# A change to a kernel

A Trainium2 kernel in raw Bass. Each change is traced through the code before it is run; then its result is given, and at the end why.

## The inputs

The reference program's inputs, by name, type and shape:

~~~text
L0_attn_hidden_states: float32 [1, 1024, 256]
L0_attn_q_proj_w: float32 [3072, 256]
L0_attn_kv_a_proj_w: float32 [128, 256]
L0_attn_kv_a_ln_w: float32 [64]
L0_attn_kv_b_proj_w: float32 [4096, 64]
L0_attn_o_proj_w: float32 [256, 2048]
L0_ffn_router_weight: float32 [64, 256]
L0_ffn_gate_up_proj: float32 [64, 256, 192]
L0_ffn_down_proj: float32 [64, 96, 256]
L1_attn_w_f: float32 [256, 256]
L1_attn_w_i: float32 [256, 256]
L1_attn_w_v: float32 [256, 256]
L1_attn_w_q: float32 [256, 256]
L1_attn_w_ro: float32 [256, 256]
L1_attn_w_aux: float32 [256, 256]
L1_attn_w_up: float32 [256, 256]
L1_attn_w_gate: float32 [256, 256]
L1_attn_w_down: float32 [256, 256]
L1_attn_init_state: float32 [256]
L1_ffn_router_w: float32 [256, 8]
L1_ffn_w1: float32 [8, 256, 1024]
L1_ffn_w2: float32 [8, 512, 256]
L1_ffn_w_gate: float32 [256, 1024]
L1_ffn_w_up: float32 [256, 1024]
L1_ffn_w_down: float32 [1024, 256]
~~~

## The kernel

This version passes the check below. Parts that the changes do not touch are left out, as marked.

~~~python
import concourse.bass as bass
from concourse import mybir
from contextlib import ExitStack
P = 128
T, HID = 1024, 256
TILES = T // P
HC = HID // P
HEADS, NOPE, ROPE, VDIM, RANK = 16, 128, 64, 128, 64
QDIM = NOPE + ROPE
PAIRS = HEADS // 2
LN_EPS, RMS_EPS = 1e-5, 1e-6
BANK = 512
MASKED = -1e30
# ... lines 14 to 23 stand in the diff
                                 mybir.dt.int32, mybir.dt.uint32)
    ALU, ACT, AX = mybir.AluOpType, mybir.ActivationFunctionType, mybir.AxisListType
    ctx = ExitStack()
    with ctx:
        def sb(name, shape, dt=f32):
            return ctx.enter_context(nc.sbuf_tensor(name, shape, dt))
        def sem(name):
            return ctx.enter_context(nc.semaphore(name))
        def carve(area):
            at = [0]
# ... lines 34 to 46 left out
        area2 = sb("area2", [P, 4 * HC * T])
        area3 = sb("area3", [P, 8192])
        area4 = sb("area4", [P, 6144])
        cutA2, cutA3, cutB4 = carve(area2), carve(area3), carve(area4)
        cutB3, cutC2, cutC3, cutD3, cutD4 = (carve(a) for a in (area3, area2, area3, area3, area4))
        ident = sb("ident", [P, P])
        ident_bf = sb("ident_bf", [P, P], bf16)
# ... lines 54 to 95 stand in the diff
        ones_bf = sb("ones_bf", [P, P], bf16)
        iota_e = sb("iota_e", [P, E0])
        spare = cutB4(TILES, TOP0)
# ... lines 99 to 106 left out
        place = cutB4(E0)
# ... lines 108 to 113 left out
        send_i = sb("send_i", [P, TILES, TOP0], i32)
# ... lines 115 to 129 left out
        forget, igate, value, lgate, state, zq, readout, local = (cutC3(2, HC, P) for _ in range(8))
# ... lines 131 to 137 stand in the diff
        last_rows = area1[:, 0:TILES * TOP1 * HID].rearrange("p (t k n) -> p t k n", t=TILES, k=TOP1)
# ... lines 139 to 143 left out
        shw_hi, shw_lo = (k[:].rearrange("p (u m c n) -> p u m c n", u=2, m=2, c=HC) for k in (kT_hi, kT_lo))
        hs = cutD3(SC, BANK)
        cutE3 = carve(area3[:, TILES * HID + HC * T:])
# ... lines 147 to 153 stand in the diff
        lg1 = sb("lg1", [P, TILES, E1])
# ... lines 155 to 175 left out
        xe_d = nc.dram_tensor("xe_d", (SLOTS + T * TOP0, HID), f32).ap()
        ye_d = nc.dram_tensor("ye_d", (SLOTS, HID), f32).ap()
        banks = [ctx.enter_context(nc.psum_tensor(f"scores{u}", [P, 2 * BANK], f32)) for u in range(2)]
# ... lines 179 to 203 stand in the diff
        block = ctx.enter_context(nc.Block())
        zeroed, ld_router0, x1T_psd, x1T_done, logits_done, logits_read, chosen_done, place_done, place_read, send_done = (
            sem(n) for n in ("zeroed", "ld_router0", "x1T_psd", "x1T_done", "logits_done", "logits_read", "chosen_done",
                             "place_done", "place_read", "send_done"))
        sent = [sem(f"sent0_{u}") for u in range(2)]
# ... lines 209 to 229 left out
        (xdT_ps, xdT_done, f1_ready, sgd_done, hd_done, hdT_ps, hdT_done, yd_ps, yd_done, final_step, result_done) = (
            sem(n) for n in ("xdT_ps", "xdT_done", "f1_ready", "sgd_done", "hd_done", "hdT_ps", "hdT_done", "yd_ps",
                             "yd_done", "final_step", "result_done"))
        last_in = [sem(f"last_in{t}") for t in range(TILES)]
        st_out = [sem(f"st_out{u}") for u in range(2)]
# ... lines 235 to 241 stand in the diff
            def link(ins):
# ... lines 243 to 256 left out
        def before(n, end):
            return not isinstance(n, int) or n < end
# ... lines 259 to 265 left out
        def past(n, first):
            return not isinstance(n, int) or n >= first
        def hold(eng, signal, value):
            eng.wait_ge(signal, value)
            eng.sem_inc(passed, 1)
        def rank2(t):
# ... lines 272 to 299 stand in the diff
            sp.dma_start(wkv_a[:], wkv_aT.rearrange("(c p) n -> p c n", p=P)).then_inc(ld_kv, 16)
            sp.dma_start(wkb[:], wkv_b.rearrange("(h a p) r -> a p h r", a=2, p=P)[0]).then_inc(ld_head[0], 16)
            sp.dma_start(lnw[:], bass.AP(kv_ln.tensor, 0, [[0, P], [1, RANK]])).then_inc(ld_head[1], 16)
            wq_v = wq.rearrange("(h d) n -> d h n", d=QDIM)
            wr_v = wq_ropeT.rearrange("(c p) (h r) -> p c h r", p=P, h=HEADS)
            wv_v = wkv_b.rearrange("(h a p) r -> a p h r", a=2, p=P)[1]
            wo_v = woT.rearrange("(h p) n -> p h n", p=P)
# ... lines 307 to 313 stand in the diff
            sp.dma_start(x_in[:], x.rearrange("(t p) n -> p t n", p=P)).then_inc(ld_x, 16)
            with sp.Fori(1, PAIRS) as j:
                for u in range(2):
                    sp.wait_ge(wvo_ps, 2 * j - 1 + u)
# ... lines 318 to 333 stand in the diff
            dn_v = down0.rearrange("e i n -> i e n")
            xe_v = xe_d[0:SLOTS, :].rearrange("(e p) n -> p e n", p=P)
            def load_weights(e, u):
# ... lines 337 to 339 left out
                sp.dma_start(dn_w[:, u:u + 2, :], dn_v[:, bass.ds(e, 2), :]).then_inc(ld_dn[u // 2], 16)
            def load_rows(e, u):
                if past(e, RING):
# ... lines 343 to 348 stand in the diff
# ... lines 349 to 393 left out
        def _(pool):
# ... lines 395 to 399 left out
            pool.affine_select(out=ident[:], in_=ident[:], compare_op=ALU.not_equal, fill=1.0, base=0,
# ... lines 401 to 407 stand in the diff
# ... lines 408 to 422 left out
# ... lines 423 to 476 stand in the diff
                        pool.wait_ge(combined, t - 1)
                    pool.sem_inc(passed, 1)
                    pool.tensor_copy(fetch_now[:, u, :], fetch_flat[:, bass.ds(t * TOP0, TOP0)]).then_inc(gath_idx, 1)
# ... lines 480 to 487 left out
            part = 6
# ... lines 489 to 517 left out
        def _(act):
# ... lines 519 to 532 left out
            with act.Fori(1, PAIRS) as j:
                weff_copy(2 * j, 0)
                q_copy(2 * j - 1, 1)
# ... lines 536 to 591 stand in the diff
# ... lines 592 to 711 left out
        def _(dve):
# ... lines 713 to 716 left out
            def split_weff(h, u, i):
# ... lines 718 to 721 left out
                dve.tensor_copy(weff_hi[:, u], weff[:, u]).then_inc(dve_w, 1)
                dve.wait_ge(dve_w, h + 1)
                dve.tensor_tensor(weff_lo[:, u], weff[:, u], weff_hi[:, u].bitcast(f32),
# ... lines 725 to 731 stand in the diff
            dve.wait_ge(dve_step, 1)
            dve.tensor_scalar(ms[:], ms[:], 1.0 / RANK, RMS_EPS, ALU.mult, ALU.add).then_inc(dve_step, 1)
            split_weff(0, 0, 0)
            split_weff(1, 1, 0)
            dve.tensor_copy(keys[:, :, RANK:], kv_ps[:, :, RANK:]).then_inc(keys_done, 1)
            dve.wait_ge(dve_step, 3)
            dve.wait_ge(ld_head[1], 16 + 64)
# ... lines 739 to 746 stand in the diff
            dve.tensor_tensor(kT_lo[:], banks[1][:], kT_hi[:].bitcast(f32), ALU.subtract).then_inc(k_split, 1)
            wvo_copy(0)
            with dve.Fori(1, PAIRS) as j:
# ... lines 750 to 772 stand in the diff
                dve.bn_aggr(mv[:, s, :], stats[:]).then_inc(dve_ln, 1)
                dve.wait_ge(dve_ln, 2 * k + 2)
                dve.tensor_scalar(mv[:, s, 1:2], mv[:, s, 1:2], eps, None, ALU.add).then_inc(var_done, 1)
            def normalise(k, src, dst, s=0):
                dve.wait_ge(rstd_done, k + 1)
                return dve.tensor_scalar(dst, src, mv[:, s, 0:1], rstd[:, s:s + 1], ALU.subtract, ALU.mult)
# ... lines 779 to 792 stand in the diff
            def read_logits(t):
                dve.wait_ge(logits_done, t + 1)
                dve.tensor_copy(logits, logits_ps).then_inc(logits_read, 1)
            def choose(t):
                link = chain(dve, route_step, 13 * t)
                dve.wait_ge(logits_read, t + 1)
                link(dve.max(top_v[:, t, :], logits))
                link(dve.max_index(top_i[:, t, :], top_v[:, t, :], logits))
                link(dve.match_replace(left, top_v[:, t, :], logits, -3e38))
                link(dve.tensor_tensor(chosen[:, t, :], logits, left, ALU.not_equal))
                if t + 1 < TILES:
                    link(dve.tensor_tensor(chosen_before[:, t + 1, :], chosen_before[:, t, :], chosen[:, t, :], ALU.add))
                else:
                    dve.sem_inc(route_step, 1)
                dve.tensor_copy(top_f[:, t, :], top_i[:, t, :]).then_inc(chosen_done, 1)
            def assign(t):
                link = chain(dve, route_step, 13 * t + 5)
                dve.wait_ge(place_read, t + 1)
                dve.wait_ge(chosen_done, t + 1)
                shape = [P, TOP0, E0]
                dve.wait_ge(consts0, 4)
                link(dve.tensor_tensor(onehot, iota_e[:].unsqueeze(1).broadcast_to(shape),
                                       top_f[:, t, :].unsqueeze(2).broadcast_to(shape), ALU.is_equal))
                link(dve.tensor_tensor(placed, onehot, place.unsqueeze(1).broadcast_to(shape), ALU.mult))
                yield
                link(dve.tensor_reduce(place8[:, t, :], placed, AX.X, ALU.add))
                dve.tensor_scalar(valid[:, t, :], place8[:, t, :], float(CAP), None, ALU.is_lt)
                link(dve.tensor_scalar(slot_t[:], place8[:, t, :], float(CAP - 1), None, ALU.min))
                link(dve.scalar_tensor_tensor(slot[:, t, :], top_f[:, t, :], float(CAP), slot_t[:], ALU.mult, ALU.add))
                link(dve.tensor_tensor(slot_t[:], slot[:, t, :], spare[:, t, :], ALU.subtract))
                link(dve.tensor_tensor(slot_t[:], slot_t[:], valid[:, t, :], ALU.mult))
# ... lines 824 to 876 stand in the diff
            dve.tensor_tensor(weight[:], top_v, top_v[:, :, 0:1].broadcast_to(shape), ALU.subtract).then_inc(exp0, 1)
# ... lines 878 to 953 left out
            def finish_mix(t, u):
                normalise(rank3(t), y[:], x1_flat[:, bass.ds(t * HID, HID)], 1).then_inc(x3_done, 1)
            weight_flat = weight[:].rearrange("p t k -> p (t k)")
# ... lines 957 to 963 stand in the diff
# ... lines 964 to 982 left out
            def split_x3(b):
                for c in range(HC):
                    part = slice(b * BANK, (b + 1) * BANK)
# ... lines 986 to 1100 left out
        def _(pe):
            def product3(out_ap, lhs, rhs, start, stop):
                (lh, ll), (rh, rl) = lhs, rhs
                pe.matmul(out_ap, lh, rh, start=start, stop=False)
                pe.matmul(out_ap, lh, rl, start=False, stop=False)
                return pe.matmul(out_ap, ll, rh, start=False, stop=stop)
# ... lines 1107 to 1113 left out
            def absorb(h, u, i):
# ... lines 1115 to 1117 left out
                for c in range(HC):
                    last = pe.matmul(pT[u][:, c * RANK:(c + 1) * RANK], wq_h[:, u, c * P:(c + 1) * P],
                                     wkb[:, bass.ds(h, 1), :], start=True, stop=True)
# ... lines 1121 to 1127 stand in the diff
                if not (isinstance(h, int) and h < 2):
                    pe.wait_ge(qT_done, h - 1)
# ... lines 1130 to 1150 left out
                project_q(2 * j, 0)
# ... lines 1152 to 1203 stand in the diff
            def route(t):
                pe.wait_ge(ld_router0, 16)
                pe.wait_ge(x1T_done, t + 1)
                for c in range(HC):
                    last = pe.matmul(logits_ps, x1T[:, c, :], router0[:, c, :], start=c == 0, stop=c == HC - 1)
                last.then_inc(logits_done, 1)
            def count_places(t):
# ... lines 1211 to 1259 stand in the diff
            count_places(TILES - 1)
# ... lines 1261 to 1309 left out
            def project(t, u, part):
                bank = rec_ps[u][part]
# ... lines 1312 to 1495 left out
~~~

## The check

Each version is built for the chip and then run in the instruction-level simulator with its race detector on. The run must end, and the outputs must be finite and agree with the reference within bounds. A version can fail by a data race, a semaphore race, a deadlock, NaN or inf, wrong values, a read of memory that it has not written, or a refusal by the build. The simulator fills memory that was never written with NaN and refuses most reads of bytes that still belong to an earlier tile.

## Change 1, to the kernel above

~~~diff
--- before.py
+++ after.py
@@ -14,10 +14,12 @@
 E0, TOP0, CAP, I0 = 64, 8, 128, 96
 SLOTS = E0 * CAP
 E1, TOP1, I1, SH = 8, 2, 512, 1024
-ACT_ROUNDS = 2
-FREE = 3
+QUAD = 4
+SETS = HEADS // QUAD
+GROUPS = TILES * SETS
+ROWS_KEPT = 10
 BLOCKS = T * TOP1 // P + E1 - 1
-ZEROINGS = SLOTS // T + -(-BLOCKS * P // T)
+ZEROINGS = SLOTS // T + -(-BLOCKS * P // (T // 2))
 def build(nc, x, xT, wq, wq_ropeT, wkv_aT, kv_ln, wkv_b, woT, router0T, gate_up0, down0, w_in, init_state,
           w_mix, router1, w1, w2, sh_gate, sh_up, sh_down, out):
     f32, f32r, bf16, i32, u32 = (mybir.dt.float32, mybir.dt.float32r, mybir.dt.bfloat16,
@@ -54,42 +56,47 @@
         causal = sb("causal", [P, P], bf16)
         minus_half = sb("minus_half", [P, TILES])
         x_in = cutA2(TILES, HID)
+        prob_rows = [area2[:, 2048 + 1024 * m:3072 + 1024 * m] for m in range(6)] + [
+            area4[:, 1024 + 1024 * m:2048 + 1024 * m] for m in range(ROWS_KEPT - 6)]
         xT_in = cutA2(HC, T)
+        sq = cutA2(TILES, RANK)
+        keys = cutA2(TILES, P)
         xT_hi = sb("xT_hi", [P, HC, T], f32r)
         xT_lo = sb("xT_lo", [P, HC, T], f32r)
         wkv_a = cutA3(HC, P)
         lnw = sb("lnw", [P, RANK])
         wkb = cutA3(HEADS, RANK)
         wq_h = cutA3(2, HID)
-        wv_h = cutA3(2, RANK)
+        wv_h = cutA3(2, 2, RANK)
         wo_h = cutA3(2, HID)
         weff = cutA3(2, HC, P)
         weff_hi = sb("weff_hi", [P, 2, HC, P], f32r)
         weff_lo = sb("weff_lo", [P, 2, HC, P], f32r)
-        wvo = cutA3(PAIRS * HID)
+        wvo = cutA3(HEADS * HID)
         qT = area1
         q_hi = sb("q_hi", [P, 2, P], f32r)
         q_lo = sb("q_lo", [P, 2, P], f32r)
-        sq = cutA3(TILES, RANK)
+        q_his = [q_hi[:]] + [weff_hi[:, u] for u in range(2)]
+        q_los = [q_lo[:]] + [weff_lo[:, u] for u in range(2)]
         ms = sb("ms", [P, TILES])
         rms = sb("rms", [P, TILES])
-        keys = cutA3(TILES, P)
-        latent = cutA3(TILES, RANK + 1)
+        latent = xT_hi[:, 1].rearrange("p (t r) -> p t r", t=TILES)
         kT_hi = sb("kT_hi", [P, T], f32r)
         kT_lo = sb("kT_lo", [P, T], f32r)
         neg_max = sb("neg_max", [P, 2])
-        probs = cutA2(2, T)
-        probsT = cutA2(2, T)
-        rsum = sb("rsum", [P, 2])
-        ctx_n = sb("ctx_n", [P, P])
-        ctxT = sb("ctxT", [P, P])
+        pT_hi = [xT_hi[:, 0, u * BANK:(u + 1) * BANK] for u in range(2)]
+        pT_lo = [xT_lo[:, 0, u * BANK:(u + 1) * BANK] for u in range(2)]
+        rsum = sb("rsum", [P, 3, QUAD])
+        rinv = sb("rinv", [P, 3, QUAD])
         y = sb("y", [P, HID])
+        sgd = sb("sgd", [P, 2, BANK])
+        ctxT = sgd
         zeros_bf = sb("zeros_bf", [P, HID], bf16)
         stats = sb("stats", [P, 6])
         mv = sb("mv", [P, 2, 2])
         rstd = sb("rstd", [P, 2])
         x1 = sb("x1", [P, TILES, HID])
-        zero_rows = area4[:, 6144 - 2 * T:]
+        zero_rows = area4[:, 6144 - T:]
         cutB4b = carve(area4[:, 1024:])
         router0 = sb("router0", [P, HC, E0])
         earlier = sb("earlier", [P, P], bf16)
@@ -131,7 +138,6 @@
         x2T = cutC3(2, HC, P)
         y_even, y_odd = cutC3(HID), cutC3(HID)
         init2 = sb("init2", [P, HC])
-        send_now = sb("send_now", [P, 2], i32)
         fetch_now = sb("fetch_now", [P, 2, TOP0], i32)
         w1_s = area1
         w2_s = area2
@@ -147,7 +153,6 @@
         xd, xdT = cutE3(2, HID), cutE3(2, HC, P)
         hd, hdT = cutE3(BANK), cutE3(2, BANK)
         yd = hs[:, SC - 1, :].rearrange("p (u n) -> p u n", u=2)
-        sgd = sb("sgd", [P, 2, BANK])
         router1_s = sb("router1_s", [P, HC, E1])
         iota_b = sb("iota_b", [P, BLOCKS])
         iota_r = sb("iota_r", [P, TILES])
@@ -179,25 +184,24 @@
         pT = [ctx.enter_context(nc.psum_tensor(f"probsT_ps{u}", [P, BANK], f32)) for u in range(2)]
         misc = ctx.enter_context(nc.psum_tensor("misc_ps", [P, BANK], f32))
         acc = ctx.enter_context(nc.psum_tensor("acc_ps", [P, BANK], f32))
-        CW = RANK + 1
-        ctx_ps = misc[:, 0:CW]
-        x1T_ps = pT[1][:, 0:HID]
-        place_ps = pT[1][:, 0:E0]
-        logits_ps = pT[1][:, 0:E0]
+        ctx_ps = misc
+        out_ps = acc[:, 0:HID]
+        x1T_ps = acc[:, HID:2 * HID]
+        place_ps = acc[:, HID:HID + E0]
+        logits_ps = acc[:, HID:HID + E0]
         half = [banks[u][:, b * BANK:(b + 1) * BANK] for u in range(2) for b in range(2)]
         ld_x, ld_xT, ld_kv = (sem(n) for n in ("ld_x", "ld_xT", "ld_kv"))
         ld_head = [sem(f"ld_head{u}") for u in range(2)]
         consts, made = sem("consts"), sem("made")
-        x_split, kv_ready, sq_done, keys_done, kT_ps, k_split = (
-            sem(n) for n in ("x_split", "kv_ready", "sq_done", "keys_done", "kT_ps", "k_split"))
+        x_split, kv_ready, sq_done, keys_done, kT_ps, k_split, lat_split = (
+            sem(n) for n in ("x_split", "kv_ready", "sq_done", "keys_done", "kT_ps", "k_split", "lat_split"))
         weff_ps, weff_f32, weff_split, wvo_ps, wvo_done, qT_ps, qT_done = (
             sem(n) for n in ("weff_ps", "weff_f32", "weff_split", "wvo_ps", "wvo_done", "qT_ps", "qT_done"))
         q_half, q_split, scores_ready, max_ready, probs_ready = (
             sem(n) for n in ("q_half", "q_split", "scores_ready", "max_ready", "probs_ready"))
-        pT_ps = [sem(f"pT_ps{c}") for c in range(2)]
-        pT_done = [sem(f"pT_done{c}") for c in range(2)]
-        ctx_ready, rsum_done, ctx_normed, ctxT_psd, ctxT_done, acc_ready, acc_read = (
-            sem(n) for n in ("ctx_ready", "rsum_done", "ctx_normed", "ctxT_psd", "ctxT_done", "acc_ready", "acc_read"))
+        pT_ps, hi_done, lo_done, ctx_step, ctx_copied, rinv_done, out_ready, out_read = (
+            sem(n) for n in ("pT_ps", "hi_done", "lo_done", "ctx_step", "ctx_copied", "rinv_done", "out_ready",
+                             "out_read"))
         dve_w, dve_ln = sem("dve_w"), sem("dve_ln")
         dve_step, var_done, rstd_done, x1_done, stored = (
             sem(n) for n in ("dve_step", "var_done", "rstd_done", "x1_done", "stored"))
@@ -235,7 +239,6 @@
         rec_ps = [[half[0], half[1], half[2]], [half[3], pT[0], pT[1]]]
         passed = sem("passed")
         shw_half, shw_split, x3T_half, x3T_split = (sem(n) for n in ("shw_half", "shw_split", "x3T_half", "x3T_split"))
-        send_idx = sem("send_idx")
         x1_flat = x1[:].rearrange("p t n -> p (t n)")
         def chain(eng, signal, base=0):
             count = [0]
@@ -272,28 +275,24 @@
             return TILES + (t if isinstance(t, int) and t < 2 else 2 * t - 2)
         def rank3(t):
             return TILES + (2 * t + 3 if not isinstance(t, int) or t < TILES - 2 else TILES + t)
-        def nth(qt, h):
-            return qt * HEADS + h
-        def chunks(qt):
-            return 1 if qt < 4 else 2
-        def ctxT_ps(qt):
-            return pT[chunks(qt) - 1][:, 0:P]
-        def route_at(qt):
-            return PAIRS - 1 if qt < TILES - 1 else FREE
-        def pairs_of(eng, body, qt):
-            if qt == TILES - 1:
-                for j in range(PAIRS):
-                    body(j)
-                return
-            for j in range(FREE):
-                body(j)
-            with eng.Fori(FREE, PAIRS - 1) as j:
-                body(j)
-            body(PAIRS - 1)
-        def ahead(qt, j, u):
-            if isinstance(j, int) and j == PAIRS - 1:
-                return None if qt == TILES - 1 else (qt + 1, u, nth(qt + 1, u))
-            return qt, 2 * j + 2 + u, nth(qt, 2 * j + 2 + u)
+        def tile_of(G):
+            return G // SETS
+        def blocks_to(G):
+            q, g = divmod(G, SETS)
+            return SETS * q * (q + 1) // 2 + g * (q + 1)
+        def steps_at(G, place):
+            if not 0 <= G < GROUPS:
+                return []
+            n = tile_of(G) + 1
+            return [k for k in range(n + 1) if k * 8 // (n + 1) == place]
+        def row_of(n):
+            return prob_rows[n % ROWS_KEPT]
+        def stat_of(n):
+            return n // QUAD % 3, n % QUAD
+        def head_slots(body):
+            for G in range(GROUPS + 2):
+                for i in range(QUAD):
+                    body(G, i, QUAD * G + i)
         @block.sync
         def _(sp):
             sp.dma_start(xT_in[:], xT.rearrange("(c p) t -> p c t", p=P)).then_inc(ld_xT, 16)
@@ -307,7 +306,7 @@
             def load_head(h, u):
                 sp.dma_start(wq_h[:, u, :], wq_v[0:P, h, :]).then_inc(ld_head[u], 16)
                 sp.dma_start(weff[:, u, :, RANK:], wr_v[:, :, h, :]).then_inc(ld_head[u], 16)
-                sp.dma_start(wv_h[:, u, :], wv_v[:, h, :]).then_inc(ld_head[u], 16)
+                sp.dma_start(wv_h[:, u], wv_v[:, h, :].unsqueeze(1).broadcast_to([P, 2, RANK])).then_inc(ld_head[u], 16)
                 sp.dma_start(wo_h[:, u, :], wo_v[:, h, :]).then_inc(ld_head[u], 16)
             load_head(0, 0)
             load_head(1, 1)
@@ -318,16 +317,16 @@
                     sp.wait_ge(weff_split, 2 * j - 1 + u)
                     for dst, src in ((wq_h[:, u, :], wq_v[0:P, bass.ds(2 * j + u, 1), :]),
                                      (weff[:, u, :, RANK:], wr_v[:, :, bass.ds(2 * j + u, 1), :]),
-                                     (wv_h[:, u, :], wv_v[:, bass.ds(2 * j + u, 1), :]),
+                                     (wv_h[:, u], wv_v[:, bass.ds(2 * j + u, 1), :].broadcast_to([P, 2, RANK])),
                                      (wo_h[:, u, :], wo_v[:, bass.ds(2 * j + u, 1), :])):
                         sp.dma_start(dst, src).then_inc(ld_head[u], 16)
             sp.dma_start(router0[:], router0T.rearrange("(c p) e -> p c e", p=P)).then_inc(ld_router0, 16)
             sp.wait_ge(consts0, 1)
             for b in range(SLOTS // T):
-                sp.dma_start(xe_d[b * T:(b + 1) * T, :].rearrange("(p a) n -> p (a n)", p=P),
-                             zero_rows[:]).then_inc(zeroed, 16)
-            for b in range(0, BLOCKS * P, T):
-                n = min(T, BLOCKS * P - b)
+                sp.dma_start(xe_d[b * T:(b + 1) * T, :].rearrange("(p b a) n -> p b (a n)", p=P, b=2),
+                             zero_rows[:].unsqueeze(1).broadcast_to([P, 2, T])).then_inc(zeroed, 16)
+            for b in range(0, BLOCKS * P, T // 2):
+                n = min(T // 2, BLOCKS * P - b)
                 sp.dma_start(xd_d[b:b + n, :].rearrange("(p a) n -> p (a n)", p=P),
                              zero_rows[:, 0:n * HID // P]).then_inc(zeroed, 16)
             gu_v = gate_up0.rearrange("e (c p) f -> p e c f", p=P)
@@ -343,6 +342,7 @@
                     sp.wait_ge(xeT_ps, e + 2 - RING)
                 sp.dma_start(xe[:, u:u + 2, :], xe_v[:, bass.ds(e, 2), :]).then_inc(ld_xe[u // 2], 16)
             sp.wait_ge(zeroed, 16 * ZEROINGS)
+            sp.wait_ge(pT_ps, blocks_to(GROUPS))
             for e in range(0, RING, 2):
                 load_weights(e, e)
             sp.wait_ge(x1_done, TILES)
@@ -401,7 +401,6 @@
                                pattern=[[-1, P]], channel_multiplier=1).then_inc(made, 1)
             pool.affine_select(out=causal[:], in_=causal[:], compare_op=ALU.is_ge, fill=MASKED, base=0,
                                pattern=[[-1, P]], channel_multiplier=1).then_inc(made, 1)
-            pool.memset(latent[:, :, RANK:], 1.0)
             pool.wait_ge(made, 6)
             pool.tensor_copy(ident_bf[:], ident[:]).then_inc(consts, 1)
             pool.memset(zero_rows[:], 0.0).then_inc(consts0, 1)
@@ -423,54 +422,37 @@
             pool.memset(cb1[:, 0, :], 0.0).then_inc(consts1, 1)
             pool.wait_ge(dve_step, 2)
             pool.tensor_tensor(rms[:], ms[:], minus_half[:], ALU.pow).then_inc(dve_step, 1)
-            def split_q(qt, h, u, n):
-                if qt < ACT_ROUNDS:
-                    if past(n, 2):
-                        pool.wait_ge(scores_ready, n - 1)
-                    pool.sem_inc(passed, 1)
-                    pool.tensor_copy(q_hi[:, u, :], qT[:, bass.ds(h * T + qt * P, P)]).then_inc(q_half, 1)
-                hold(pool, q_half, n + 1)
-                pool.tensor_tensor(q_lo[:, u, :], qT[:, bass.ds(h * T + qt * P, P)], q_hi[:, u, :].bitcast(f32),
-                                   ALU.subtract).then_inc(q_split, 1)
+            def split_q(m):
+                qt, h = divmod(2 * m, HEADS)
+                two = qT[:, h * T:(h + 2) * T].rearrange("p (h t) -> p h t", h=2)[:, :, qt * P:(qt + 1) * P]
+                if m >= 3:
+                    pool.wait_ge(scores_ready, 2 * (m - 3) + 2)
+                pool.tensor_copy(q_his[m % 3], two).then_inc(q_half, 1)
+                pool.wait_ge(q_half, m + 1)
+                pool.tensor_tensor(q_los[m % 3], two, q_his[m % 3].bitcast(f32), ALU.subtract).then_inc(q_split, 1)
             def rstd_of(k, s=0):
                 pool.wait_ge(var_done, k + 1)
                 pool.tensor_tensor(rstd[:, s:s + 1], mv[:, s, 1:2], minus_half[:, 0:1], ALU.pow).then_inc(rstd_done, 1)
-            pool.wait_ge(qT_done, HEADS - 1)
-            def send(t, first, behind):
+            def send(t, k):
                 pool.wait_ge(send_done, t + 1)
-                for k in range(first, behind):
-                    pool.indirect_dma_start(xe_d, bass.IndirectOffsetOnAxis(send_i[:, t, k:k + 1], 0),
-                                            x1[:, t, :], None).then_inc(sent[k % 2], 16)
-            def send_one(t, j, u):
-                pool.wait_ge(send_done, t + 1)
-                if not (isinstance(j, int) and 4 * t - FREE + j == 0):
-                    hold(pool, sent[u], 16 * (4 * t - FREE + j))
-                pool.tensor_copy(send_now[:, u:u + 1],
-                                 send_flat[:, bass.ds(t * TOP0 + 2 * (j - FREE) + u, 1)]).then_inc(send_idx, 1)
-                hold(pool, send_idx, t * TOP0 + 2 * (j - FREE) + u + 1)
-                pool.indirect_dma_start(xe_d, bass.IndirectOffsetOnAxis(send_now[:, u:u + 1], 0),
-                                        x1[:, t, :], None).then_inc(sent[u], 16)
-            send_flat = send_i[:].rearrange("p t k -> p (t k)")
-            split_q(0, 0, 0, 0)
-            split_q(0, 1, 1, 1)
+                pool.indirect_dma_start(xe_d, bass.IndirectOffsetOnAxis(send_i[:, t, k:k + 1], 0),
+                                        x1[:, t, :], None).then_inc(sent[k % 2], 16)
             pool.wait_ge(qT_done, HEADS)
-            for qt in range(TILES):
-                def pair(j):
-                    for u in range(2):
-                        if ahead(qt, j, u):
-                            tile, head, n = ahead(qt, j, u)
-                            split_q(tile, head, u, n)
-                        if qt >= 2 and past(j, FREE) and before(j, PAIRS - 1):
-                            send_one(qt - 2, j, u)
-                    if qt and isinstance(j, int) and j == 1:
-                        rstd_of(qt - 1)
-                    if qt == TILES - 1 and j >= FREE + 3:
-                        send(TILES - 2, 4 * (j - FREE - 3), 4 * (j - FREE - 2))
-                if qt == 2:
+            for m in range(3):
+                split_q(m)
+            def pool_slot(G, i, n):
+                if n % 2 == 0 and n // 2 + 3 < TILES * PAIRS:
+                    split_q(n // 2 + 3)
+                t, at = divmod(n - 2 * HEADS, HEADS)
+                if t == 0 and at == 0:
                     pool.wait_ge(zeroed, 16 * ZEROINGS)
-                pairs_of(pool, pair, qt)
-            rstd_of(TILES - 1)
-            send(TILES - 1, 0, TOP0)
+                if 0 <= t < TILES - 1 and (t < TILES - 2 and at % 2 or t == TILES - 2 and at < TOP0):
+                    send(t, at // 2 if t < TILES - 2 else at)
+                if G >= SETS + 1 and G % SETS == 1 and i == QUAD - 1:
+                    rstd_of(tile_of(G) - 1)
+            head_slots(pool_slot)
+            for k in range(TOP0):
+                send(TILES - 1, k)
             def fetch(t, u, first, behind):
                 if first == 0:
                     if past(t, 2):
@@ -536,56 +518,48 @@
                 weff_copy(2 * j + 1, 1)
                 q_copy(2 * j, 0)
             q_copy(HEADS - 1, 1)
-            def exp_probs(qt, n, u):
+            def exp_probs(n):
+                qt, u = n // HEADS, n % 2
                 L = (qt + 1) * P
                 act.wait_ge(max_ready, n + 1)
-                if past(n, 2):
-                    act.wait_ge(pT_ps[0], n - 1)
-                    if qt > 4 or qt == 4 and past(n, nth(4, 2)):
-                        act.wait_ge(pT_ps[1], n - 1 - 4 * HEADS)
-                act.activation(probs[:, u, 0:L], banks[u][:, 0:L], ACT.Exp,
-                               bias=neg_max[:, u:u + 1]).then_inc(probs_ready, 1)
-            def copy_pT(qt, n, u):
-                w = min(qt + 1, 4) * P
-                act.wait_ge(pT_ps[0], n + 1)
-                act.copy(probsT[:, u, 0:w], pT[u if chunks(qt) == 1 else 0][:, 0:w]).then_inc(pT_done[0], 1)
-            def copy_ctxT(qt, m):
-                act.wait_ge(ctxT_psd, m + 1)
-                act.copy(ctxT[:], ctxT_ps(qt)).then_inc(ctxT_done, 1)
+                if n == 2:
+                    act.wait_ge(lat_split, 2)
+                if n >= ROWS_KEPT:
+                    act.wait_ge(pT_ps, blocks_to((n - ROWS_KEPT) // QUAD + 1))
+                if n >= 3 * QUAD:
+                    act.wait_ge(rinv_done, n // QUAD - 2)
+                s, k = stat_of(n)
+                act.activation(row_of(n)[:, 0:L], banks[u][:, 0:L], ACT.Exp, bias=neg_max[:, u:u + 1],
+                               accum_out=rsum[:, s, k:k + 1]).then_inc(probs_ready, 1)
+            def copy_hi(b):
+                act.wait_ge(pT_ps, b + 1)
+                if b >= 2:
+                    act.wait_ge(ctx_step, b - 1)
+                act.activation(pT_hi[b % 2], pT[b % 2][:], ACT.Copy).then_inc(hi_done, 1)
+            def copy_ctx(G):
+                act.wait_ge(ctx_step, blocks_to(G + 1))
+                if G >= 2:
+                    act.wait_ge(out_ready, QUAD * (G - 1))
+                act.copy(ctxT[:, G % 2, :], ctx_ps[:]).then_inc(ctx_copied, 1)
             def copy_x1T(t):
                 act.wait_ge(x1T_psd, t + 1)
                 if t:
                     act.wait_ge(logits_done, t)
                 act.copy(x1T[:], x1T_ps.rearrange("p (c n) -> p c n", c=HC)).then_inc(x1T_done, 1)
-            def round_q(qt, h, u, n):
-                if qt < ACT_ROUNDS:
-                    return
-                if isinstance(n, int) and n == nth(ACT_ROUNDS, 0):
-                    act.wait_ge(q_split, n)
-                hold(act, scores_ready, n - 1)
-                act.activation(q_hi[:, u, :], qT[:, bass.ds(h * T + qt * P, P)], ACT.Copy).then_inc(q_half, 1)
-            act.wait_ge(qT_done, HEADS)
-            exp_probs(0, 0, 0)
-            for qt in range(TILES):
-                def pair(j):
-                    if ahead(qt, j, 0):
-                        tile, head, n = ahead(qt, j, 0)
-                        round_q(tile, head, 0, n)
-                    copy_pT(qt, nth(qt, 2 * j), 0)
-                    exp_probs(qt, nth(qt, 2 * j + 1), 1)
-                    if ahead(qt, j, 1):
-                        tile, head, n = ahead(qt, j, 1)
-                        round_q(tile, head, 1, n)
-                    if past(qt * PAIRS + j, 1):
-                        copy_ctxT(qt, qt * PAIRS + j - 1)
-                    copy_pT(qt, nth(qt, 2 * j + 1), 1)
-                    if ahead(qt, j, 0):
-                        tile, head, n = ahead(qt, j, 0)
-                        exp_probs(tile, n, 0)
-                    if qt and isinstance(j, int) and j == FREE - 1:
-                        copy_x1T(qt - 1)
-                pairs_of(act, pair, qt)
-            copy_ctxT(TILES - 1, TILES * PAIRS - 1)
+            exp_probs(0)
+            exp_probs(1)
+            def act_slot(G, i, n):
+                for place in (2 * i, 2 * i + 1):
+                    for k in steps_at(G - 1, place):
+                        if k <= tile_of(G - 1):
+                            copy_hi(blocks_to(G - 1) + k)
+                if i == QUAD - 1 and 0 <= G - 1 < GROUPS:
+                    copy_ctx(G - 1)
+                if n + 2 < TILES * HEADS:
+                    exp_probs(n + 2)
+                if G >= SETS + 2 and G % SETS == 2 and i == 1:
+                    copy_x1T(tile_of(G) - 1)
+            head_slots(act_slot)
             copy_x1T(TILES - 1)
             act.wait_ge(exp0, 1)
             act.activation(weight[:], weight[:], ACT.Exp).then_inc(exp0, 1)
@@ -725,7 +699,7 @@
                                   ALU.subtract).then_inc(weff_split, 1)
             def wvo_copy(m):
                 hold(dve, wvo_ps, 2 * m + 2)
-                dve.tensor_copy(wvo[:, bass.ds(m * HID, HID)], misc[:, 0:HID]).then_inc(wvo_done, 1)
+                dve.tensor_copy(wvo[:, bass.ds(2 * m * HID, 2 * HID)], misc[:]).then_inc(wvo_done, 1)
             kv_ps = banks[1][:].rearrange("p (t n) -> p t n", t=TILES)
             dve.wait_ge(sq_done, 1)
             dve.tensor_reduce(ms[:], sq[:], AX.X, ALU.add).then_inc(dve_step, 1)
@@ -739,8 +713,6 @@
             for t in range(TILES):
                 dve.scalar_tensor_tensor(keys[:, t, 0:RANK], kv_ps[:, t, 0:RANK], rms[:, t:t + 1], lnw[:],
                                          ALU.mult, ALU.mult).then_inc(keys_done, 1)
-            dve.wait_ge(keys_done, TILES + 1)
-            dve.tensor_copy(latent[:, :, 0:RANK], keys[:, :, 0:RANK])
             dve.wait_ge(kT_ps, 1)
             dve.tensor_copy(kT_hi[:], banks[1][:]).then_inc(k_split, 1)
             dve.wait_ge(k_split, 1)
@@ -750,23 +722,28 @@
                 split_weff(2 * j, 0, j)
                 split_weff(2 * j + 1, 1, j)
                 wvo_copy(j)
-            def row_max(qt, n, u):
+            def row_max(n):
                 dve.wait_ge(scores_ready, n + 1)
-                dve.tensor_reduce(neg_max[:, u:u + 1], banks[u][:, 0:(qt + 1) * P], AX.X, ALU.max,
+                dve.tensor_reduce(neg_max[:, n % 2:n % 2 + 1], banks[n % 2][:, 0:(n // HEADS + 1) * P], AX.X, ALU.max,
                                   negate=True).then_inc(max_ready, 1)
-            def copy_pT(qt, n, u):
-                if chunks(qt) == 2:
-                    dve.wait_ge(pT_ps[1], n + 1 - 4 * HEADS)
-                    w = (qt + 1 - 4) * P
-                    dve.tensor_copy(probsT[:, u, BANK:BANK + w], pT[1][:, 0:w]).then_inc(pT_done[1], 1)
-            def norm_ctx(n, u, m=0):
-                dve.wait_ge(ctx_ready, n + 1)
-                dve.reciprocal(rsum[:, u:u + 1], ctx_ps[:, RANK:]).then_inc(rsum_done, 1)
-                dve.wait_ge(rsum_done, n + 1)
-                if u == 0 and not (isinstance(m, int) and m < 1):
-                    dve.wait_ge(ctxT_psd, m)
-                dve.tensor_scalar(ctx_n[:, u * RANK:(u + 1) * RANK], ctx_ps[:, 0:RANK],
-                                  rsum[:, u:u + 1], None, ALU.mult).then_inc(ctx_normed, 1)
+            def copy_lo(b):
+                dve.wait_ge(pT_ps, b + 1)
+                dve.wait_ge(hi_done, b + 1)
+                dve.tensor_tensor(pT_lo[b % 2], pT[b % 2][:], pT_hi[b % 2].bitcast(f32), ALU.subtract).then_inc(lo_done, 1)
+            def invert(G):
+                dve.wait_ge(probs_ready, QUAD * (G + 1))
+                dve.reciprocal(rinv[:, G % 3, :], rsum[:, G % 3, :]).then_inc(rinv_done, 1)
+            def add_head(n):
+                t, h = divmod(n, HEADS)
+                s, k = stat_of(n)
+                dve.wait_ge(out_ready, n + 1)
+                if h == 0:
+                    dve.wait_ge(ld_x, 16)
+                    dve.wait_ge(rinv_done, n // QUAD + 1)
+                else:
+                    dve.wait_ge(out_read, n)
+                dve.scalar_tensor_tensor(x1[:, t, :], out_ps, rinv[:, s, k:k + 1], x1[:, t, :] if h else x_in[:, t, :],
+                                         ALU.mult, ALU.add).then_inc(out_read, 1)
             def variance(k, src, eps, s=0):
                 dve.bn_stats(stats[:], src).then_inc(dve_ln, 1)
                 hold(dve, dve_ln, 2 * k + 1)
@@ -779,14 +756,11 @@
             def layernorm(k, src, dst, eps):
                 variance(k, src, eps)
                 return normalise(k, src, dst)
-            def add_residual(qt):
-                dve.wait_ge(acc_ready, (qt + 1) * PAIRS)
-                dve.wait_ge(ld_x, 16)
-                dve.tensor_tensor(y[:], acc[:, 0:HID], x_in[:, qt, :], ALU.add).then_inc(acc_read, 1)
-                dve.wait_ge(acc_read, qt + 1)
-                variance(qt, y[:], LN_EPS)
-            def finish_tile(qt):
-                normalise(qt, y[:], x1[:, qt, :]).then_inc(x1_done, 1)
+            def attention_variance(t):
+                dve.wait_ge(out_read, (t + 1) * HEADS)
+                variance(t, x1[:, t, :], LN_EPS)
+            def finish_tile(t):
+                normalise(t, x1[:, t, :], x1[:, t, :]).then_inc(x1_done, 1)
             def read_place(t):
                 dve.wait_ge(place_done, t + 1)
                 dve.tensor_copy(place, place_ps).then_inc(place_read, 1)
@@ -824,53 +798,48 @@
                 link(dve.tensor_copy(fetch_i[:, t, :], slot[:, t, :]))
                 dve.tensor_tensor(send_i[:, t, :], slot_t[:], spare[:, t, :], ALU.add).then_inc(send_done, 1)
                 yield
-            row_max(0, 0, 0)
-            row_max(0, 1, 1)
-            for qt in range(TILES):
-                parts = assign(qt - 2) if qt >= 2 else None
-                def pair(j):
-                    if past(nth(qt, 2 * j), 1):
-                        norm_ctx(nth(qt, 2 * j - 1), 1)
-                    copy_pT(qt, nth(qt, 2 * j), 0)
-                    if ahead(qt, j, 0):
-                        tile, head, n = ahead(qt, j, 0)
-                        row_max(tile, n, 0)
-                    if qt and isinstance(j, int) and j == 1:
-                        finish_tile(qt - 1)
-                    if qt >= 2 and isinstance(j, int) and j == 0:
-                        choose(qt - 2)
-                    if qt >= 2 and isinstance(j, int) and j == 2:
-                        next(parts)
-                    if qt == TILES - 1 and j == FREE + 1:
-                        choose(TILES - 2)
-                    if qt == TILES - 1 and j == FREE + 2:
-                        parts6 = assign(TILES - 2)
-                        next(parts6)
-                    norm_ctx(nth(qt, 2 * j), 0, qt * PAIRS + j)
-                    copy_pT(qt, nth(qt, 2 * j + 1), 1)
-                    if qt >= 2 and isinstance(j, int) and j == 1:
-                        read_place(qt - 2)
-                    if qt and isinstance(j, int) and j == route_at(qt):
-                        read_logits(qt - 1)
-                    if qt == TILES - 1 and j == FREE + 1:
-                        read_place(TILES - 2)
-                    if qt == TILES - 1 and j == FREE + 2:
-                        next(parts6)
-                    if ahead(qt, j, 1):
-                        tile, head, n = ahead(qt, j, 1)
-                        row_max(tile, n, 1)
-                    if qt and isinstance(j, int) and j == 0:
-                        add_residual(qt - 1)
-                    if qt >= 2 and isinstance(j, int) and j == 2:
-                        next(parts)
-                pairs_of(dve, pair, qt)
-            norm_ctx(nth(TILES, -1), 1)
-            add_residual(TILES - 1)
+            dve.wait_ge(keys_done, TILES + 1)
+            dve.wait_ge(qT_ps, HEADS)
+            dve.tensor_copy(latent[:, :, 0:RANK], keys[:, :, 0:RANK]).then_inc(lat_split, 1)
+            row_max(0)
+            dve.wait_ge(lat_split, 1)
+            dve.tensor_tensor(latent[:, :, RANK:], keys[:, :, 0:RANK], latent[:, :, 0:RANK].bitcast(f32),
+                              ALU.subtract).then_inc(lat_split, 1)
+            row_max(1)
+            places = [assign(t) for t in range(TILES)]
+            def dve_slot(G, i, n):
+                for k in steps_at(G - 1, 2 * i):
+                    if k <= tile_of(G - 1):
+                        copy_lo(blocks_to(G - 1) + k)
+                if n + 2 < TILES * HEADS:
+                    row_max(n + 2)
+                for k in steps_at(G - 1, 2 * i + 1):
+                    if k <= tile_of(G - 1):
+                        copy_lo(blocks_to(G - 1) + k)
+                if i == 1 and 0 <= G - 1 < GROUPS:
+                    invert(G - 1)
+                if 0 <= G - 2 < GROUPS:
+                    add_head(QUAD * (G - 2) + i)
+                t = tile_of(G) - 1
+                if t < 0:
+                    return
+                if (G % SETS, i) == (1, QUAD - 1):
+                    attention_variance(t)
+                if (G % SETS, i) == (2, 0):
+                    finish_tile(t)
+                if (G % SETS, i) == (2, QUAD - 1):
+                    read_logits(t)
+                    choose(t)
+                if G % SETS == 3 and i in (1, 2):
+                    if i == 1:
+                        read_place(t)
+                    next(places[t])
+            head_slots(dve_slot)
             finish_tile(TILES - 1)
             read_logits(TILES - 1)
             choose(TILES - 1)
             read_place(TILES - 1)
-            for part in assign(TILES - 1):
+            for part in places[TILES - 1]:
                 pass
             link = chain(dve, route_step, 13 * TILES)
             shape = [P, TILES, TOP0]
@@ -957,7 +926,7 @@
             dve.wait_ge(ld_router1, 32)
             dve.tensor_scalar(init2[:], init2[:], 2.0, None, ALU.mult).then_inc(dve_step, 1)
             dve.wait_ge(weight_done, 1)
-            dve.wait_ge(dve_step, 4)
+            dve.wait_ge(dve_step, 5)
             combine(0, 0)
             def step(t, u):
                 if before(t, TILES - 1):
@@ -1121,7 +1090,7 @@
                 last.then_inc(weff_ps, 1)
                 if u == 0 and not (isinstance(i, int) and i < 1):
                     pe.wait_ge(wvo_done, i)
-                pe.matmul(misc[u * RANK:(u + 1) * RANK, 0:HID], wv_h[:, u, :], wo_h[:, u, :],
+                pe.matmul(misc[:, u * HID:(u + 1) * HID], wv_h[:, u].rearrange("p a r -> p (a r)"), wo_h[:, u, :],
                           start=True, stop=True).then_inc(wvo_ps, 1)
             def project_q(h, u):
                 pe.wait_ge(weff_split, h + 1)
@@ -1152,52 +1121,53 @@
             project_q(HEADS - 1, 1)
             pe.wait_ge(weff_f32, HEADS)
             pe.wait_ge(wvo_done, PAIRS)
-            def scores(qt, n, u):
-                pe.wait_ge(q_split, n + 1)
-                if not (isinstance(n, int) and n < 2):
+            def scores(n):
+                qt, u = n // HEADS, n % 2
+                pe.wait_ge(q_split, n // 2 + 1)
+                if n >= 2:
                     pe.wait_ge(probs_ready, n - 1)
+                q = q_his[n // 2 % 3][:, u, :], q_los[n // 2 % 3][:, u, :]
                 L = (qt + 1) * P
                 for b in range(0, L, BANK):
                     w = min(BANK, L - b)
                     diag = b + w == L
-                    last = product3(banks[u][:, b:b + w], (q_hi[:, u, :], q_lo[:, u, :]),
-                                    (kT_hi[:, b:b + w], kT_lo[:, b:b + w]), True, not diag)
+                    last = product3(banks[u][:, b:b + w], q, (kT_hi[:, b:b + w], kT_lo[:, b:b + w]), True, not diag)
                     if diag:
                         last = pe.matmul(banks[u][:, L - P:L], ident_bf[:], causal[:], start=False, stop=True)
                 last.then_inc(scores_ready, 1)
-            def transpose_probs(qt, n, u, m=None):
-                pe.wait_ge(probs_ready, n + 1)
-                for c in range(chunks(qt)):
-                    if m is not None and c == 1:
-                        pe.wait_ge(ctxT_done, m)
-                    bank = pT[u if chunks(qt) == 1 else c]
-                    for k in range(4 * c, min(qt + 1, 4 * c + 4)):
-                        last = pe.transpose(bank[:, (k % 4) * P:(k % 4 + 1) * P], probs[:, u, k * P:(k + 1) * P],
-                                            ident[:])
-                    last.then_inc(pT_ps[c], 1)
-            def context(qt, n, u, between=None):
-                pe.wait_ge(pT_done[0], n + 1)
-                if between:
-                    if chunks(qt) == 2:
-                        pe.wait_ge(pT_done[1], n + 1 - 4 * HEADS)
-                    between()
-                if past(n, 1):
-                    pe.wait_ge(ctx_normed, n)
-                for k in range(qt + 1):
-                    if k == 4:
-                        pe.wait_ge(pT_done[1], n + 1 - 4 * HEADS)
-                    last = pe.matmul(ctx_ps, probsT[:, u, k * P:(k + 1) * P], latent[:, k, :],
-                                     start=k == 0, stop=k == qt)
-                last.then_inc(ctx_ready, 1)
-            def transpose_ctx(qt, m):
-                pe.wait_ge(ctx_normed, 2 * m + 2)
-                pe.transpose(ctxT_ps(qt), ctx_n[:], ident[:]).then_inc(ctxT_psd, 1)
-            def output(m, j):
-                pe.wait_ge(ctxT_done, m + 1)
-                pe.matmul(acc[:, 0:HID], ctxT[:], wvo[:, bass.ds(j * HID, HID)], start=isinstance(j, int) and j == 0,
-                          stop=isinstance(j, int) and j == PAIRS - 1).then_inc(acc_ready, 1)
+            def transpose_probs(G, k):
+                b = blocks_to(G) + k
+                pe.wait_ge(probs_ready, QUAD * (G + 1))
+                if b >= 2:
+                    pe.wait_ge(hi_done, b - 1)
+                    pe.wait_ge(lo_done, b - 1)
+                for i in range(QUAD):
+                    last = pe.transpose(pT[b % 2][:, i * P:(i + 1) * P], row_of(QUAD * G + i)[:, k * P:(k + 1) * P],
+                                        ident[:])
+                last.then_inc(pT_ps, 1)
+            def context(G, k):
+                b = blocks_to(G) + k
+                pe.wait_ge(hi_done, b + 1)
+                if k == 0:
+                    if G:
+                        pe.wait_ge(ctx_copied, G)
+                    else:
+                        pe.wait_ge(lat_split, 2)
+                pe.matmul(ctx_ps[:], latent[:, k, :], pT_hi[b % 2], start=k == 0, stop=False)
+                pe.wait_ge(lo_done, b + 1)
+                pe.matmul(ctx_ps[:], latent[:, k, :], pT_lo[b % 2], start=False, stop=k == tile_of(G)).then_inc(ctx_step, 1)
+            def output(n):
+                G, i = divmod(n, QUAD)
+                pe.wait_ge(ctx_copied, G + 1)
+                if n:
+                    pe.wait_ge(out_read, n)
+                h = n % HEADS
+                pe.matmul(out_ps, ctxT[:, G % 2, i * P:(i + 1) * P], wvo[:, h * HID:(h + 1) * HID],
+                          start=True, stop=True).then_inc(out_ready, 1)
             def transpose_x1(t):
                 pe.wait_ge(x1_done, t + 1)
+                if t:
+                    pe.wait_ge(place_read, t)
                 for c in range(HC):
                     last = pe.transpose(x1T_ps[:, c * P:(c + 1) * P], x1[:, t, c * P:(c + 1) * P], ident[:])
                 last.then_inc(x1T_psd, 1)
@@ -1211,49 +1181,33 @@
                 pe.wait_ge(chosen_done, t + 1)
                 pe.matmul(place_ps, ones_bf[:], chosen_before[:, t, :], start=True, stop=False)
                 pe.matmul(place_ps, earlier[:], chosen[:, t, :], start=False, stop=True).then_inc(place_done, 1)
-            pe.wait_ge(qT_done, HEADS - 1)
-            scores(0, 0, 0)
             pe.wait_ge(qT_done, HEADS)
-            scores(0, 1, 1)
-            for qt in range(TILES):
-                def pair(j):
-                    m = qt * PAIRS + j
-                    transpose_probs(qt, nth(qt, 2 * j), 0)
-                    if ahead(qt, j, 0):
-                        tile, head, n = ahead(qt, j, 0)
-                        scores(tile, n, 0)
-                    context(qt, nth(qt, 2 * j), 0)
-                    if past(m, 1):
-                        transpose_ctx(qt, m - 1)
-                        transpose_probs(qt, nth(qt, 2 * j + 1), 1, m)
-                    else:
-                        transpose_probs(qt, nth(qt, 2 * j + 1), 1)
-                    if ahead(qt, j, 1):
-                        tile, head, n = ahead(qt, j, 1)
-                        scores(tile, n, 1)
-                    if qt and isinstance(j, int) and j == 1:
-                        pe.wait_ge(acc_read, qt)
-                    if past(m, 1):
-                        output(m - 1, (j - 1) % PAIRS if isinstance(j, int) else j - 1)
-                    if qt >= 2 and isinstance(j, int) and j == 1:
-                        context(qt, nth(qt, 2 * j + 1), 1, lambda: count_places(qt - 2))
-                        pe.wait_ge(place_read, qt - 1)
-                    elif qt and isinstance(j, int) and j == FREE - 1:
-                        context(qt, nth(qt, 2 * j + 1), 1, lambda: transpose_x1(qt - 1))
-                        pe.wait_ge(x1T_done, qt)
-                    elif qt == TILES - 1 and j == FREE + 1:
-                        context(qt, nth(qt, 2 * j + 1), 1, lambda: count_places(TILES - 2))
-                        pe.wait_ge(place_read, TILES - 1)
-                    elif qt and isinstance(j, int) and j == route_at(qt):
-                        context(qt, nth(qt, 2 * j + 1), 1, lambda: route(qt - 1))
-                        pe.wait_ge(logits_read, qt)
-                    else:
-                        context(qt, nth(qt, 2 * j + 1), 1)
-                pairs_of(pe, pair, qt)
-            transpose_ctx(TILES - 1, TILES * PAIRS - 1)
-            output(TILES * PAIRS - 1, PAIRS - 1)
-            pe.wait_ge(acc_read, TILES)
-            pe.wait_ge(ctxT_done, TILES * PAIRS)
+            scores(0)
+            scores(1)
+            def steps(G, place):
+                for k in steps_at(G, place):
+                    if k <= tile_of(G):
+                        transpose_probs(G, k)
+                    if k:
+                        context(G, k - 1)
+            def pe_slot(G, i, n):
+                steps(G - 1, 2 * i)
+                if n + 2 < TILES * HEADS:
+                    scores(n + 2)
+                steps(G - 1, 2 * i + 1)
+                if 0 <= G - 2 < GROUPS:
+                    output(QUAD * (G - 2) + i)
+                t = tile_of(G) - 1
+                if t < 0:
+                    return
+                if (G % SETS, i) == (2, 1):
+                    transpose_x1(t)
+                if (G % SETS, i) == (2, 2):
+                    route(t)
+                if (G % SETS, i) == (3, 0):
+                    pe.wait_ge(logits_read, t + 1)
+                    count_places(t)
+            head_slots(pe_slot)
             transpose_x1(TILES - 1)
             route(TILES - 1)
             pe.wait_ge(logits_read, TILES)
~~~

### Trace

1. Hunks in order.
- Constants: QUAD 4, SETS 4, GROUPS 32, ROWS_KEPT 10; ZEROINGS counts half-size blocks.
- Buffers: `prob_rows` (area2, area4); `sq`, `keys` to area2; `latent`, `pT_hi`, `pT_lo` inside xT_hi/xT_lo; `wv_h` doubled; `wvo` HEADS*HID; `ctxT` is `sgd`; `zero_rows` halved. `send_now` goes.
- PSUM: `ctx_ps` is misc; `out_ps` is acc[:, 0:256]; x1T, place and logits move from pT[1] to acc[:, 256:512].
- Semaphores: `lat_split`, `hi_done`, `lo_done`, `ctx_step`, `ctx_copied`, `rinv_done`, `out_ready`, `out_read` replace the old set.
- SP: broadcast loads, smaller zeroings, a `pT_ps` wait before the expert weights.
- Pool: latent memset gone, paired `split_q`, unrolled sends.
- ACT, DVE, PE: unrolled slots over heads.
- Later DVE: `dve.wait_ge(dve_step, 4)` becomes 5.

2. Space. cutA3 holds 256+1024+512+256+512+512+4096 = 7168 of 8192 columns. In area2, x_in is 0:2048, xT_in 2048:4096, sq 4096:4608, keys 4608:5632. Rows 0 to 5 take 2048:8192; rows 6 to 9 take area4 1024:5120, and zero_rows 5120:6144. All fit, and x_in is untouched.

3. Do probability rows overwrite live keys? Row 2 starts at 4096. `exp_probs(2)` does `act.wait_ge(lat_split, 2)`, reached only after both latent instructions have read keys. That closes it. Latent lives in xT_hi[:, 1], last read by q projection; `dve.wait_ge(qT_ps, HEADS)` precedes the first write. Row 0 lies over xT_in, which the x split reads; those lines are left out.

4. Row reuse. Head 10 reuses row 0, in group 0: `pT_ps >= blocks_to(1)` = 1, the only block of group 0. ACT issues exp_probs(10) in slot n=8 (G=2), and the block is transposed by PE at G=1. Last head 127 reuses head 117's row, group 29: blocks_to(30) is needed, transposed in G=30, and exp_probs(127) is issued at n=125, G=31. No cycle here.

5. Block pipeline. For tile 0, steps_at gives k=0 at place 0 and k=1 at place 4: transpose, then context(0). For tile 7, nine steps occupy places 0,0,1,2,3,4,5,6,7. transpose b waits hi and lo of b-2; ACT copy_hi(b) waits ctx_step b-1, so context b-2 has read pT_hi, and the lo matmul of b-2 has finished before pT_lo is rewritten, since copy_lo waits hi_done b+1. Closed.

6. Context numerics. latent is [hi | lo] as 128 stationary columns, so ctx_ps rows 0:64 and 64:128 hold the two partial products. `wv_h` is broadcast over 2, so wvo has the same rows in both halves, and the output matmul adds them. Accumulation is alone in misc: start at k=0, with copy_ctx releasing it by `ctx_copied`. rsum comes from ACT's accumulator; invert(G) waits `probs_ready` 4(G+1). exp_probs at n=12 reuses set 0 after rinv_done 2, so the old sum was read. rinv set 0 is rewritten by invert(3) at G=4, i=1, while add_head(0..3) ran at G=2. Closed.

7. Queries. split_q(m) for m>=3 waits scores_ready 2(m-3)+2, the second score of pair m-3. Pool issues split_q(3) at slot 0, and scores(1) is already queued. Closed. Weff splits share that storage; Pool waits qT_done 16 before writing, so projection is over.

8. acc bank. PE at G=6, i=1 issues output(17), then transpose_x1(0) after x1_done 1. DVE's add_head(17) waits out_ready 18 and reads acc[:, 0:256]. finish_tile(0) precedes add_head(17) on DVE, so x1_done does not order that read before the transpose into acc[:, 256:512]. The bytes are disjoint but the bank is the same.

9. Likewise output(18) may run while ACT performs copy_x1T(0): PE's slot waits are `q_split` 15, exp of head 26, copies of the block from slot 25, `ctx_copied` 5 and out_read 18, none of them behind copy_x1T. The Trainium skill's PSUM page says that two engines on one bank and quadrant collide even at disjoint columns. So a bank conflict is possible; it depends on two accesses coinciding, or on a checker that judges by bank. This stays open as a possible B.

10. Written bits in acc: every group in acc (output, route, place) is issued contiguously on PE, so `start=True` on out_ps cannot break an open accumulation. place and logits reuse is ordered by `logits_read` and `place_read`. Closed.

11. Sends: for t<6, eight odd slots of tile t+2 carry one send each; t=6 uses slots n=128 to 135, after the last head, and t=7 runs after the loop. Total 64. send_done for t comes at G%4=3 of tile t+1, before tile t+2. Closed. ZEROINGS is 8 + ceil(79*128/512) = 28, and SP issues 8 + 20 = 28.

12. `dve.wait_ge(dve_step, 5)`. What brings dve_step to 5? Printed increments: `tensor_reduce(ms...)` gives 1, the `tensor_scalar(ms...)` 2, Pool's `rms` pow 3, `init2` 4. The old wait of 4, placed after init2, matches that count exactly. The diff adds no increment of dve_step and removes none; the new latent and keys code counts on lat_split and keys_done.

13. A fifth increment could only be in left-out lines such as 878 to 953, which are the same in both versions. Were one there, the passing wait of 4 would not have covered init2. On the printed lines the count stops at 4, and combine(0, 0) and everything after it on DVE never starts; PE, ACT, Pool and the output stores then starve.

14. Weighing. The dve_step wait holds on every schedule if the printed count is complete, and the run cannot end. The acc sharing of steps 8 and 9 is second, since its overlap is a matter of timing. The forecast is a hang at the wait for 5, with a bank conflict as the alternative.

Verdict before the run: it deadlocks (chance of passing: 14 in 100).

### Result

The version failed with a data race.

~~~text
PsumBankConflict: PSUM bank conflict (core 0): DVE READ(acc_ps) and the earlier PE WRITE(acc_ps) both use PSUM bank 7, partitions 0-31, and nothing orders them: the earlier instruction is PE instruction #442 and engine DVE is only synchronized with PE instructions through #440.
Prior Instruction I-5961 :  PE Matmult out=[dt.float32@acc_ps_set+384:[[512, 128], [1, 128]]] in=[dt.float32@ident_set:[[128, 128], [1, 128]], dt.float32@x1_set+128:[[2048, 128], [1, 128]]] start_tensor_calc=True stop_tensor_calc=True is_transpose=True tile_size=(128, 128) tile_position=(0, 0)  update:S[x1T_psd]++1
Current Instruction I-3081 : DVE TensorScalarPtr wait:S[out_read]>=17 out=[dt.float32@x1_set+256:[[2048, 128], [1, 256]]] in=[dt.float32@acc_ps_set:[[512, 128], [1, 256]], dt.float32@rinv_set+5:[[12, 128], [1, 1]], dt.float32@x1_set+256:[[2048, 128], [1, 256]]] op0=AluOpType.mult reverse0=False op1=AluOpType.add reverse1=False apply_transpose=False is_tensor_scalar_addr=False is_scalar_tensor_tensor=True is_tensor_tensor_scan=False negate_second_output=False  update:S[out_read]++1
~~~

## Trying a fix

Step 8 found it: I-5961 is `transpose_x1(0)` (x1T_psd, `acc_ps_set+384`), I-3081 is `add_head(17)`; DVE knows PE through #440, not #442. Step 9's copy and the logits and place groups need the same ordering; step 12's count needs 4.

~~~diff
--- before.py
+++ after.py
@@ -927,5 +927,5 @@
             dve.tensor_scalar(init2[:], init2[:], 2.0, None, ALU.mult).then_inc(dve_step, 1)
             dve.wait_ge(weight_done, 1)
-            dve.wait_ge(dve_step, 5)
+            dve.wait_ge(dve_step, 4)
             combine(0, 0)
             def step(t, u):
@@ -1196,15 +1196,21 @@
                     scores(n + 2)
                 steps(G - 1, 2 * i + 1)
+                t = tile_of(G) - 1
+                if t >= 0 and (G % SETS, i) == (3, 0):
+                    pe.wait_ge(logits_read, t + 1)
+                if t >= 0 and (G % SETS, i) == (3, 2):
+                    pe.wait_ge(place_read, t + 1)
                 if 0 <= G - 2 < GROUPS:
                     output(QUAD * (G - 2) + i)
-                t = tile_of(G) - 1
                 if t < 0:
                     return
+                if (G % SETS, i) in ((2, 1), (2, 2), (3, 0)):
+                    pe.wait_ge(out_read, QUAD * (G - 2) + i + 1)
                 if (G % SETS, i) == (2, 1):
                     transpose_x1(t)
+                    pe.wait_ge(x1T_done, t + 1)
                 if (G % SETS, i) == (2, 2):
                     route(t)
                 if (G % SETS, i) == (3, 0):
-                    pe.wait_ge(logits_read, t + 1)
                     count_places(t)
             head_slots(pe_slot)
~~~

Before each side group PE waits for the last `add_head`; before the next conflicting `output` it waits for `x1T_done`, `logits_read` or `place_read`. Each awaited reader needs only PE work already issued, so no cycle appears. `dve_step` at 4 matches the printed increments and the passing kernel. The remaining risk is a fault hidden behind the first one, likely in left-out users of area4 or in a later phase. Chance of passing: 77 in 100.

The patched version passed the check.

The run confirms that the patched program ends with right outputs and no bank conflict; it was not run on a chip. The patch cures the conflict: each `out_read`, `x1T_done`, `logits_read` and `place_read` wait separates two engines' accesses to `acc`. It gives up the overlap of PE's next work with those reads and keeps the new layout. The `dve_step` hunk was not tested alone, so the hang is not proven.

## Why change 1 failed

The deciding rule is on the Trainium skill's PSUM page: two engines that share a bank and quadrant need an order, even at disjoint columns. In the passing kernel the transposes, logits and places went to `pT[1]`, and the printed attention code put only `output` sums in `acc`.

A chip would be exposed too: the PSUM page measures an error status and mostly wrong reads when such accesses overlap.

The trace in hindsight. Step 8 names the exact pair. Step 9 leaves the conflict open: "it depends on two accesses coinciding, or on a checker that judges by bank". Step 14 ranks it below the wait because "its overlap is a matter of timing". Step 14 assumed that an unordered bank conflict counts only on overlap. The check needs only a missing order. The conflict also lies in slots of the attention loop, long before `combine(0, 0)`, so even a certain hang there is met later.

Steps 12 and 13 remain likely as a second fault: the printed increments of `dve_step` reach 4, and the patched version restores `dve.wait_ge(dve_step, 4)`. The wait for 5 was never reached, and no run tested it alone.

Step 9's second pair, ACT's `copy_x1T(0)` against `output(18)`, also holds from the printed waits. The patched version closes it with `x1T_done`.

Two counts in the trace are wrong, though neither hides a fault. In step 6, `exp_probs(12)` waits `rinv_done` for 12 // 4 - 2 = 1, not 2; `invert(0)` gives it after reading set 0. In step 11, `BLOCKS` is 16 + 8 - 1 = 23, not 79, so `ZEROINGS` is 8 + 6 = 14, and SP issues 8 + 6 = 14.

To carry over. When a change packs a second tensor into a PSUM bank, check that any two accesses by different engines to the same bank and quadrant are ordered, whatever their columns. Rank an unordered pair by program position, not by likelihood of overlap.
